# A change to a kernel

A Trainium2 kernel in raw Bass. Each change is traced through the code before it is run; then its result is given, and at the end why.

## The inputs

From the reference program:

~~~python
kernel_name = 'mk_xattn_seq_d2_seqx_r4_de43a6'
~~~

The reference program's inputs, by name, type and shape:

~~~text
x: float32 [16, 128, 256]
ctx_768: float32 [16, 128, 192]
L0_xattn_ln1_w: float32 [256]
L0_xattn_ln1_b: float32 [256]
L0_xattn_ln2_w: float32 [192]
L0_xattn_ln2_b: float32 [192]
L0_xattn_ln3_w: float32 [256]
L0_xattn_ln3_b: float32 [256]
L0_xattn_Wq: float32 [256, 256]
L0_xattn_Wkv: float32 [192, 512]
L0_xattn_Wproj: float32 [256, 256]
L0_xattn_bproj: float32 [256]
L0_xattn_W1: float32 [256, 1024]
L0_xattn_b1: float32 [1024]
L0_xattn_W2: float32 [1024, 256]
L0_xattn_b2: float32 [256]
L1_xattn_norm_w: float32 [256]
L1_xattn_wq: float32 [256, 256]
L1_xattn_wkv: float32 [192, 512]
L1_xattn_wout: float32 [256, 256]
~~~

## The kernel

This version passes the check below.

~~~python
import concourse.bass as bass
from concourse import mybir
from contextlib import ExitStack
fp32 = mybir.dt.float32
ALU = mybir.AluOpType
ACT = mybir.ActivationFunctionType
AX = mybir.AxisListType
NB, TOK, C1, C2, H = 16, 128, 256, 192, 16
HD = C1 // H
HID = 4 * C1
KT = C1 // 128
C2B = C2 - 128
NG = 4
GH = H // NG
MH = 128 // HD
VW = HD + 1
HM = HID // 128
NP = NB // 2
EPS = 1e-5
EPS_L2 = 1e-12
STEPS_A = NB + 4
STEPS_C = NB + 5
LOADED = 16
SCATTER = MH * LOADED
def known(n):
    return isinstance(n, int)
def ok(tile):
    return not known(tile) or 0 <= tile < NB
def wait(eng, sem, count):
    if not known(count) or count > 0:
        eng.wait_ge(sem, count)
def pipeline(eng, step, steps, peeled=6):
    for s in range(peeled):
        step(s // 2, s % 2)
    with eng.Fori(0, (NB - peeled) // 2) as i:
        for j in range(2):
            step(i + peeled // 2, j)
    for s in range(NB, steps):
        step(s // 2, s % 2)
def build(nc, x, ctx, ln1_w, ln1_b, ln2_w, ln2_b, ln3_w, ln3_b, Wq, Wkv, Wproj, bproj, W1, b1, W2, b2,
          norm_w, wq, wkv, wout, rope, out):
    es = ExitStack()
    with es:
        def sb(name, *shape):
            return es.enter_context(nc.sbuf_tensor(name, list(shape), fp32))
        def ps(name):
            return es.enter_context(nc.psum_tensor(name, [128, 512], fp32))
        def sem(name):
            return es.enter_context(nc.semaphore(name))
        ident = sb("ident", 128, 128)
        eps_t = sb("eps_t", 128, 2)
        minus_half = sb("minus_half", 128, 2 * H)
        x_all = sb("x_all", 128, NB, C1)
        ctx_in = sb("ctx_in", 128, 2, C2)
        xn = sb("xn", 128, 2, C1)
        yn = sb("yn", 128, 2, C2)
        inT = sb("inT", 128, 2, 4, TOK)
        qkT = sb("qkT", 128, 2, 4, TOK)
        kmask = sb("kmask", 128, 2, H, TOK)
        vals = sb("vals", 128, 2, H, VW)
        P = sb("P", 128, NG, 512)
        PT = sb("PT", 128, NG, 512)
        oT = sb("oT", 128, 512)
        on = sb("on", 128, C1)
        onT = sb("onT", 128, KT, TOK)
        row_sums_inv = sb("row_sums_inv", 128, H)
        row_max = sb("row_max", 128, NG, GH)
        stats = sb("stats", 128, 2, 12)
        wait_carrier = sb("wait_carrier", 128, 1)
        mean_var = sb("mean_var", 128, 2, 4)
        var_eps = sb("var_eps", 128, 2, 2)
        rstd = sb("rstd", 128, 2, 2)
        Wq_s = sb("Wq_s", 128, KT, C1)
        Wkv_s = sb("Wkv_s", 128, 2, 2 * C1)
        Wproj_s = sb("Wproj_s", 128, KT, C1)
        W1_s = sb("W1_s", 128, KT, HID)
        W2_s = sb("W2_s", 128, HM, C1)
        wq_s = sb("wq_s", 128, KT, C1)
        wkv_s = sb("wkv_s", 128, 2, 2 * C1)
        wout_s = sb("wout_s", 128, KT, C1)
        ln_cols = sb("ln_cols", 128, 7, KT)
        b1_cols = sb("b1_cols", 128, HM)
        b1_all = sb("b1_all", 128, HM)
        ln2b_wide = sb("ln2b_wide", 128, 2, 128)
        qk_bias = sb("qk_bias", 128, 4)
        v_bias = sb("v_bias", 128, C1)
        bproj_row = sb("bproj_row", 128, C1)
        b2_row = sb("b2_row", 128, C1)
        rope_t = sb("rope_t", 128, 2, HD)
        lnT = sb("lnT", 128, KT, 2 * TOK)
        hT = sb("hT", 128, HM, 2 * TOK)
        mean_sq = sb("mean_sq", 128, 2, 1)
        x_sq = sb("x_sq", 128, C1)
        rot_a = sb("rot_a", 128, 2 * C1)
        rot_b = sb("rot_b", 128, 2 * C1)
        rot = sb("rot", 128, 2, 2 * C1)
        rot_sq = sb("rot_sq", 128, 2 * C1)
        norm_sq = sb("norm_sq", 128, 2, 2 * H)
        norm_sq_min = sb("norm_sq_min", 128, 2, 2 * H)
        norm_inv = sb("norm_inv", 128, 2, 2 * H)
        qk_unit = sb("qk_unit", 128, 2 * C1)
        y_out = sb("y_out", 128, 2, C1)
        bank_s = [ps(f"bank_s{n}") for n in range(4)]
        bank_o = ps("bank_o")
        bank_y = ps("bank_y")
        bank_t = ps("bank_t")
        bank_qk = ps("bank_qk")
        in_loaded = [sem(f"in_loaded{j}") for j in range(2)]
        w_att_loaded, w_out_loaded, w_mlp_loaded, w_b1_loaded = sem("w_att"), sem("w_out"), sem("w_mlp"), sem("w_b1")
        const_ready, ident_ready, zero_ready = sem("const_ready"), sem("ident_ready"), sem("zero_ready")
        wide_ready, bias_mm, w_att_ready, w_mlp_ready = sem("wide_ready"), sem("bias_mm"), sem("w_att_ready"), sem("w_mlp_ready")
        def att_sems(n):
            names = ("stats_raw", "stats_ready", "var_ready", "rstd_ready", "norm_done", "in_transposed", "inT_ready",
                     "qk_mm", "qk_ready", "v_mm", "v_ready", "scores", "maxed", "shifted", "exped", "w_transposed",
                     "wT_ready", "av", "oT_ready", "o_back", "recip", "on_ready", "on_transposed", "onT_ready",
                     "proj_mm", "res_ready", "bias_added")
            return {k: sem(f"{n}_{k}") for k in names}
        A, C = att_sems("a"), att_sems("c")
        a_scattered = [sem(f"a_scattered{j}") for j in range(2)]
        c_scattered = [sem(f"c_scattered{j}") for j in range(2)]
        c_loaded = [sem(f"c_loaded{j}") for j in range(2)]
        c_stored = [sem(f"c_stored{j}") for j in range(2)]
        c_rope, c_turned, c_rot, c_rot_sq, c_norm_sq, c_norm_min, c_norm_inv, c_unit, c_unit_T = (
            sem(f"c_{k}") for k in ("rope", "turned", "rot", "rot_sq", "norm_sq", "norm_min", "norm_inv", "unit", "unit_T"))
        b_stats_raw, b_stats, b_var, b_rstd, b_norm, b_bias, b_T, b_lnT, b_w1, b_gelu, b_w2, b_x = (
            sem(f"b_{k}") for k in ("stats_raw", "stats", "var", "rstd", "norm", "bias", "T", "lnT", "w1", "gelu", "w2", "x"))
        block = es.enter_context(nc.Block())
        def tile_of(t):
            return x_all[:, bass.ds(t, 1), :].rearrange("p b c -> p (b c)")
        def heads(ap, n=H):
            return ap.rearrange("p (h d) -> p h d", h=n)
        def each(col, n, width):
            return col.unsqueeze(2).broadcast_to([128, n, width])
        @block.sync
        def _(sp):
            def load_in(t, j, loaded):
                if loaded is in_loaded:
                    sp.dma_start(tile_of(t), x[bass.ds(t, 1)].rearrange("b p c -> p (b c)")).then_inc(loaded[j], LOADED)
                sp.dma_start(ctx_in[:, j, :], ctx[bass.ds(t, 1)].rearrange("b p c -> p (b c)")).then_inc(loaded[j], LOADED)
            def scatter(j, scattered):
                for h in range(MH):
                    r = slice(HD * h, HD * h + HD)
                    sp.dma_start(kmask[r, j, h:H:MH, :], qkT[r, j, 2:4, :]).then_inc(scattered[j], LOADED)
            for j in range(2):
                load_in(j, j, in_loaded)
            sp.dma_start(Wkv_s[:, 0, :], Wkv[0:128, :]).then_inc(w_att_loaded, LOADED)
            sp.dma_start(Wkv_s[0:C2B, 1, :], Wkv[128:C2, :]).then_inc(w_att_loaded, LOADED)
            sp.dma_start(Wq_s[:, :, :], Wq.rearrange("(t p) n -> p t n", p=128)).then_inc(w_att_loaded, LOADED)
            sp.dma_start(Wproj_s[:, :, :], Wproj.rearrange("(t p) n -> p t n", p=128)).then_inc(w_out_loaded, LOADED)
            sp.dma_start(bproj_row[:, :], bproj.unsqueeze(0).broadcast_to([128, C1])).then_inc(w_out_loaded, LOADED)
            sp.dma_start(b2_row[:, :], b2.unsqueeze(0).broadcast_to([128, C1])).then_inc(w_out_loaded, LOADED)
            sp.dma_start(W1_s[:, :, :], W1.rearrange("(t p) n -> p t n", p=128)).then_inc(w_mlp_loaded, LOADED)
            sp.dma_start(W2_s[:, :, :], W2.rearrange("(t p) n -> p t n", p=128)).then_inc(w_mlp_loaded, LOADED)
            sp.dma_start(wq_s[:, :, :], wq.rearrange("(t p) n -> p t n", p=128)).then_inc(w_mlp_loaded, LOADED)
            sp.dma_start(wkv_s[:, 0, :], wkv[0:128, :]).then_inc(w_mlp_loaded, LOADED)
            sp.dma_start(wkv_s[0:C2B, 1, :], wkv[128:C2, :]).then_inc(w_mlp_loaded, LOADED)
            sp.dma_start(wout_s[:, :, :], wout.rearrange("(t p) n -> p t n", p=128)).then_inc(w_mlp_loaded, LOADED)
            sp.wait_ge(zero_ready, 3)
            def step_a(p, j):
                s = 2 * p + j
                if ok(s + 2):
                    sp.wait_ge(A["norm_done"], 2 * s + 2)
                    load_in(s + 2, j, in_loaded)
                if ok(s - 1):
                    sp.wait_ge(A["qk_ready"], s)
                    scatter(1 - j, a_scattered)
            def step_c(p, j):
                s = 2 * p + j
                if ok(s + 2):
                    sp.wait_ge(C["in_transposed"], s + 1)
                    load_in(s + 2, j, c_loaded)
                if ok(s - 2):
                    sp.wait_ge(c_unit_T, s - 1)
                    scatter(j, c_scattered)
                if ok(s - 5):
                    sp.wait_ge(C["res_ready"], s - 4)
                    sp.dma_start(out[bass.ds(s - 5, 1)].rearrange("b p c -> p (b c)"), y_out[:, 1 - j, :])\
                        .then_inc(c_stored[1 - j], LOADED)
            def run(step, steps):
                for s in range(6):
                    step(s // 2, s % 2)
                with sp.Fori(0, (NB - 8) // 2) as i:
                    for j in range(2):
                        step(i + 3, j)
                for s in range(NB - 2, steps):
                    step(s // 2, s % 2)
            run(step_a, STEPS_A)
            sp.wait_ge(A["norm_done"], 2 * NB)
            for j in range(2):
                load_in(j, j, c_loaded)
            run(step_c, STEPS_C)
            for j in range(2):
                sp.wait_ge(c_stored[j], NP * LOADED)
        @block.gpsimd
        def _(pool):
            nc.gpsimd.memset(ident[:, :], 0.0).then_inc(ident_ready, 1)
            nc.gpsimd.memset(minus_half[:, :], -0.5).then_inc(const_ready, 1)
            nc.gpsimd.memset(eps_t[:, :], EPS).then_inc(const_ready, 1)
            pool.wait_ge(ident_ready, 1)
            nc.gpsimd.affine_select(out=ident[:, :], in_=ident[:, :], compare_op=ALU.not_equal, fill=1.0, base=0,
                                    pattern=[[-1, 128]], channel_multiplier=1).then_inc(ident_ready, 1)
            for j in range(2):
                nc.gpsimd.memset(kmask[:, j, :, :], 0.0).then_inc(zero_ready, 1)
            nc.gpsimd.memset(vals[:, :, :, :], 1.0).then_inc(zero_ready, 1)
            def step_a(p, j):
                t = 2 * p + j
                if ok(t):
                    pool.wait_ge(A["stats_ready"], 2 * t + 2)
                    nc.gpsimd.tensor_tensor(var_eps[:, j, :], mean_var[:, j, 1:4:2], eps_t[:, :], ALU.add)\
                        .then_inc(A["var_ready"], 1)
                    pool.wait_ge(A["var_ready"], t + 1)
                    nc.gpsimd.tensor_tensor(rstd[:, j, :], var_eps[:, j, :], minus_half[:, 0:2], ALU.pow)\
                        .then_inc(A["rstd_ready"], 1)
                    pool.wait_ge(A["norm_done"], 2 * t + 2)
                    nc.gpsimd.tensor_tensor(tile_of(t), tile_of(t), bproj_row[:, :], ALU.add)\
                        .then_inc(A["bias_added"], 1)
            pool.wait_ge(const_ready, 2)
            pool.wait_ge(w_out_loaded, 3 * LOADED)
            pipeline(pool, step_a, STEPS_A)
            def norm_b(p):
                pool.wait_ge(b_stats, 2 * p + 2)
                nc.gpsimd.tensor_tensor(var_eps[:, :, 0], mean_var[:, :, 1], eps_t[:, :], ALU.add).then_inc(b_var, 1)
                pool.wait_ge(b_var, p + 1)
                nc.gpsimd.tensor_tensor(rstd[:, :, 0], var_eps[:, :, 0], minus_half[:, 0:2], ALU.pow).then_inc(b_rstd, 1)
                pool.wait_ge(b_norm, 2 * p + 2)
                for j in range(2):
                    nc.gpsimd.tensor_tensor(tile_of(2 * p + j), tile_of(2 * p + j), b2_row[:, :], ALU.add).then_inc(b_bias, 1)
            norm_b(0)
            with pool.Fori(0, NP - 1) as i:
                norm_b(i + 1)
            def step_c(p, j):
                t = 2 * p + j
                if ok(t):
                    pool.wait_ge(C["stats_ready"], t + 1)
                    nc.gpsimd.tensor_tensor(var_eps[:, j, 0:1], mean_sq[:, j, :], eps_t[:, 0:1], ALU.add)\
                        .then_inc(C["var_ready"], 1)
                    pool.wait_ge(C["var_ready"], t + 1)
                    nc.gpsimd.tensor_tensor(rstd[:, j, 0:1], var_eps[:, j, 0:1], minus_half[:, 0:1], ALU.pow)\
                        .then_inc(C["rstd_ready"], 1)
                if ok(t - 1):
                    pool.wait_ge(c_norm_min, t)
                    nc.gpsimd.tensor_tensor(norm_inv[:, 1 - j, :], norm_sq_min[:, 1 - j, :], minus_half[:, :], ALU.pow)\
                        .then_inc(c_norm_inv, 1)
            pipeline(pool, step_c, STEPS_C)
        @block.scalar
        def _(act):
            for n, v in enumerate((ln1_w, ln1_b, ln2_w, ln2_b)):
                if n < 2:
                    act.dma_start(ln_cols[:, n, :], v.rearrange("(t p) -> p t", p=128), allow_slow_non_contiguous=True).then_inc(w_att_loaded, LOADED)
                else:
                    act.dma_start(ln_cols[:, n, 0:1], v[0:128].unsqueeze(1)).then_inc(w_att_loaded, LOADED)
                    act.dma_start(ln_cols[0:C2B, n, 1:2], v[128:C2].unsqueeze(1)).then_inc(w_att_loaded, LOADED)
            for n, v in enumerate((ln3_w, ln3_b, norm_w)):
                act.dma_start(ln_cols[:, 4 + n, :], v.rearrange("(t p) -> p t", p=128), allow_slow_non_contiguous=True).then_inc(w_b1_loaded, LOADED)
            act.dma_start(b1_cols[:, :], b1.rearrange("(t p) -> p t", p=128), allow_slow_non_contiguous=True).then_inc(w_b1_loaded, LOADED)
            act.dma_start(rope_t[:, :, :], rope).then_inc(w_b1_loaded, LOADED)
            def inputs_T(t, j, S):
                act.wait_ge(S["in_transposed"], t + 1)
                wait(act, S["v_mm"], t - 1)
                nc.scalar.activation(inT[:, j, 0:3, :], bank_t[:, 0:3 * TOK].rearrange("p (a b) -> p a b", a=3), ACT.Copy)\
                    .then_inc(S["inT_ready"], 1)
                nc.scalar.activation(inT[0:C2B, j, 3, :], bank_t[0:C2B, 3 * TOK:], ACT.Copy).then_inc(S["inT_ready"], 1)
            def out_T(f, S):
                act.wait_ge(S["av"], NG * f + NG)
                wait(act, S["o_back"], f)
                nc.scalar.activation(oT[:, :], bank_o[:, :], ACT.Copy).then_inc(S["oT_ready"], 1)
            def on_T(f, S):
                act.wait_ge(S["on_transposed"], f + 1)
                wait(act, S["proj_mm"], f)
                nc.scalar.activation(onT[:, :, :], bank_y[:, 0:C1].rearrange("p (a b) -> p a b", a=KT), ACT.Copy)\
                    .then_inc(S["onT_ready"], 1)
            def step_a(p, j):
                s = 2 * p + j
                a = s - 2
                def exp(g):
                    if ok(a):
                        act.wait_ge(A["shifted"], NG * a + g + 1)
                        nc.scalar.activation(P[:, g, :], P[:, g, :], ACT.Exp, scale=HD ** -0.5).then_inc(A["exped"], 1)
                def weights_T(tile, g):
                    if ok(tile):
                        c = NG * tile + g
                        act.wait_ge(A["w_transposed"], c + 1)
                        wait(act, A["av"], c - 3)
                        nc.scalar.activation(PT[:, g, :], bank_s[2 + g % 2][:, :], ACT.Copy).then_inc(A["wT_ready"], 1)
                if ok(s - 4):
                    on_T(s - 4, A)
                weights_T(a - 1, 2)
                exp(0)
                weights_T(a - 1, 3)
                exp(1)
                if ok(s):
                    inputs_T(s, j, A)
                weights_T(a, 0)
                if ok(a - 1):
                    out_T(a - 1, A)
                exp(2)
                weights_T(a, 1)
                exp(3)
            pipeline(act, step_a, STEPS_A)
            def lnT_b(p, later):
                act.wait_ge(b_T, p + 1)
                if later:
                    act.wait_ge(b_w1, 4 * p)
                nc.scalar.activation(lnT[:, :, :], bank_t[:, :].rearrange("p (a b) -> p a b", a=KT), ACT.Copy)\
                    .then_inc(b_lnT, 1)
            def gelu_b(p, later):
                for u in range(4):
                    act.wait_ge(b_w1, 4 * p + u + 1)
                    if later and u == 0:
                        act.wait_ge(b_w2, 2 * p)
                    for k in range(2):
                        m = 2 * u + k
                        last = nc.scalar.activation(hT[:, m, :], bank_s[u][:, 256 * k:256 * k + 256], ACT.Gelu,
                                                    bias=b1_all[:, m:m + 1])
                    last.then_inc(b_gelu, 1)
            act.wait_ge(w_mlp_ready, 3)
            lnT_b(0, False)
            gelu_b(0, False)
            with act.Fori(0, NP - 1) as i:
                lnT_b(i + 1, True)
                gelu_b(i + 1, True)
            def step_c(p, j):
                s = 2 * p + j
                a = s - 3
                def exp(g):
                    if ok(a):
                        c = NG * a + g
                        act.wait_ge(C["scores"], c + 1)
                        wait(act, C["av"], c - 3)
                        nc.scalar.activation(PT[:, g, :], bank_s[g][:, :], ACT.Exp, scale=HD ** 0.5).then_inc(C["exped"], 1)
                exp(0)
                if ok(a - 1):
                    out_T(a - 1, C)
                exp(1)
                if ok(s - 1):
                    act.wait_ge(c_rot, s)
                    wait(act, c_norm_sq, s - 1)
                    nc.scalar.activation(rot_sq[:, :], rot[:, 1 - j, :], ACT.Square).then_inc(c_rot_sq, 1)
                exp(2)
                if ok(s - 2):
                    act.wait_ge(c_turned, s - 1)
                    wait(act, C["scores"], NG * (s - 3))
                    wait(act, c_scattered[j], SCATTER * (p - 1))
                    nc.scalar.activation(qkT[:, j, :, :], bank_qk[:, :].rearrange("p (a b) -> p a b", a=4), ACT.Copy)\
                        .then_inc(c_unit_T, 1)
                if ok(s):
                    inputs_T(s, j, C)
                exp(3)
                if ok(a - 1):
                    on_T(a - 1, C)
            pipeline(act, step_c, STEPS_C)
        @block.tensor
        def _(pe):
            mm = nc.tensor.matmul
            pe.wait_ge(w_att_loaded, 9 * LOADED)
            pe.wait_ge(wide_ready, 2)
            rows = (128, C2B)
            for m in range(KT):
                for k in range(KT):
                    mm(bank_qk[:, m:m + 1], Wq_s[:, k, 128 * m:128 * m + 128], ln_cols[:, 1, k:k + 1],
                       start=k == 0, stop=k == KT - 1)
            for m in range(KT):
                for k, r in enumerate(rows):
                    mm(bank_qk[:, 2 + m:3 + m], Wkv_s[0:r, k, 128 * m:128 * m + 128], ln_cols[0:r, 3, k:k + 1],
                       start=k == 0, stop=k == 1)
            for k, r in enumerate(rows):
                last = mm(bank_t[:, 0:C1], ln2b_wide[0:r, k, :], Wkv_s[0:r, k, C1:], start=k == 0, stop=k == 1)
            last.then_inc(bias_mm, 1)
            pe.wait_ge(w_mlp_loaded, 6 * LOADED)
            pe.wait_ge(w_b1_loaded, 5 * LOADED)
            for m in range(HM):
                for k in range(KT):
                    last = mm(bank_y[:, m:m + 1], W1_s[:, k, 128 * m:128 * m + 128], ln_cols[:, 5, k:k + 1],
                              start=k == 0, stop=k == KT - 1)
            last.then_inc(bias_mm, 1)
            pe.wait_ge(w_att_ready, 4)
            pe.wait_ge(w_mlp_ready, 3)
            pe.wait_ge(ident_ready, 2)
            def inputs_T(j, xs, ys, S):
                for k in range(KT):
                    nc.tensor.transpose(bank_t[:, 128 * k:128 * k + 128], xs[:, j, 128 * k:128 * k + 128], ident[:, :])
                nc.tensor.transpose(bank_t[:, 256:384], ys[:, j, 0:128], ident[:, :])
                nc.tensor.transpose(bank_t[0:C2B, 384:512], ys[:, j, 128:C2], ident[:, :]).then_inc(S["in_transposed"], 1)
            def values(j, w, S):
                for k, r in enumerate(rows):
                    last = mm(bank_t[:, 0:C1], inT[0:r, j, 2 + k, :], w[0:r, k, C1:], start=k == 0, stop=k == 1)
                last.then_inc(S["v_mm"], 1)
            def weighted(a, g, j, S):
                if not ok(a):
                    return
                pe.wait_ge(S["wT_ready"] if S is A else S["exped"], NG * a + g + 1)
                if g == 0:
                    pe.wait_ge(S["v_ready"], a + 1)
                    wait(pe, S["oT_ready"], a)
                for r in range(GH):
                    last = mm(bank_o[32 * r:32 * r + VW, 128 * g:128 * g + 128], vals[:, j, GH * g + r, :],
                              PT[:, g, 128 * r:128 * r + 128], start=True, stop=True)
                last.then_inc(S["av"], 1)
            def back(f, S):
                if ok(f):
                    pe.wait_ge(S["oT_ready"], f + 1)
                    wait(pe, S["res_ready"], f)
                    for g in range(NG):
                        last = nc.tensor.transpose(bank_y[:, 128 * g:128 * g + 128], oT[:, 128 * g:128 * g + 128], ident[:, :])
                    last.then_inc(S["o_back"], 1)
            def normed_T(f, S):
                if ok(f):
                    pe.wait_ge(S["on_ready"], f + 1)
                    for k in range(KT):
                        last = nc.tensor.transpose(bank_y[:, 128 * k:128 * k + 128], on[:, 128 * k:128 * k + 128], ident[:, :])
                    last.then_inc(S["on_transposed"], 1)
            def project(f, w, S):
                if ok(f):
                    pe.wait_ge(S["onT_ready"], f + 1)
                    for k in range(KT):
                        last = mm(bank_y[:, 0:C1], onT[:, k, :], w[:, k, :], start=k == 0, stop=k == KT - 1)
                    last.then_inc(S["proj_mm"], 1)
            def step_a(p, j):
                s = 2 * p + j
                a, i = s - 2, 1 - j
                def score(g):
                    if ok(a):
                        c = NG * a + g
                        if g == 0:
                            pe.wait_ge(A["qk_ready"], a + 1)
                            pe.wait_ge(a_scattered[j], SCATTER * p)
                        wait(pe, A["shifted"], c - 1)
                        mm(bank_s[g % 2][:, :], qkT[:, j, g // 2, :], kmask[:, j, GH * g:GH * g + GH, :],
                           start=True, stop=True).then_inc(A["scores"], 1)
                def weights_T(tile, g):
                    if ok(tile):
                        c = NG * tile + g
                        pe.wait_ge(A["exped"], c + 1)
                        wait(pe, A["wT_ready"], c - 1)
                        for r in range(GH):
                            last = nc.tensor.transpose(bank_s[2 + g % 2][:, 128 * r:128 * r + 128],
                                                       P[:, g, 128 * r:128 * r + 128], ident[:, :])
                        last.then_inc(A["w_transposed"], 1)
                score(0)
                normed_T(s - 4, A)
                weights_T(a - 1, 2)
                if ok(s - 1):
                    pe.wait_ge(A["inT_ready"], 2 * s)
                    wait(pe, A["qk_ready"], s - 1)
                    for m in range(KT):
                        for k in range(KT):
                            mm(bank_qk[:, 128 * m:128 * m + 128], Wq_s[:, k, 128 * m:128 * m + 128], inT[:, i, k, :],
                               start=k == 0, stop=k == KT - 1)
                weighted(a - 1, 1, i, A)
                score(1)
                if ok(s - 1):
                    for m in range(KT):
                        for k, r in enumerate(rows):
                            last = mm(bank_qk[:, 256 + 128 * m:384 + 128 * m], Wkv_s[0:r, k, 128 * m:128 * m + 128],
                                      inT[0:r, i, 2 + k, :], start=k == 0, stop=k == 1)
                    last.then_inc(A["qk_mm"], 1)
                weights_T(a - 1, 3)
                project(s - 4, Wproj_s, A)
                weighted(a - 1, 2, i, A)
                score(2)
                if ok(s):
                    pe.wait_ge(A["norm_done"], 2 * s + 2)
                    wait(pe, A["v_ready"], s - 1)
                    inputs_T(j, xn, yn, A)
                weights_T(a, 0)
                weighted(a - 1, 3, i, A)
                score(3)
                weights_T(a, 1)
                if ok(s - 1):
                    wait(pe, A["inT_ready"], 2 * s + 2 if ok(s) else 2 * s)
                    values(i, Wkv_s, A)
                back(a - 1, A)
                weighted(a, 0, j, A)
            pe.wait_ge(w_out_loaded, 3 * LOADED)
            pipeline(pe, step_a, STEPS_A)
            pe.wait_ge(A["v_ready"], NB)
            pe.wait_ge(A["shifted"], NG * NB)
            pe.wait_ge(A["wT_ready"], NG * NB)
            pe.wait_ge(A["oT_ready"], NB)
            pe.wait_ge(A["res_ready"], NB)
            def turn_b(p):
                pe.wait_ge(b_norm, 2 * p + 2)
                for k in range(KT):
                    for j in range(2):
                        n = 2 * k + j
                        last = nc.tensor.transpose(bank_t[:, 128 * n:128 * n + 128], xn[:, j, 128 * k:128 * k + 128], ident[:, :])
                last.then_inc(b_T, 1)
            def up_b(p, later):
                pe.wait_ge(b_lnT, p + 1)
                for u in range(4):
                    if later:
                        pe.wait_ge(b_gelu, 4 * p + u - 3)
                    for m in (2 * u, 2 * u + 1):
                        for k in range(KT):
                            last = mm(bank_s[u][:, 256 * (m % 2):256 * (m % 2) + 256], W1_s[:, k, 128 * m:128 * m + 128],
                                      lnT[:, k, :], start=k == 0, stop=k == KT - 1)
                    last.then_inc(b_w1, 1)
            def down_b(p, later):
                for j, bank in enumerate((bank_o, bank_y)):
                    if later:
                        pe.wait_ge(b_x, 2 * p + j - 1)
                    for m in range(HM):
                        if j == 0 and m % 2 == 0:
                            pe.wait_ge(b_gelu, 4 * p + m // 2 + 1)
                        last = mm(bank[:, 0:C1], hT[:, m, 128 * j:128 * j + 128], W2_s[:, m, :], start=m == 0, stop=m == HM - 1)
                    last.then_inc(b_w2, 1)
            turn_b(0)
            up_b(0, False)
            turn_b(1)
            down_b(0, False)
            with pe.Fori(0, NP - 2) as i:
                up_b(i + 1, True)
                turn_b(i + 2)
                down_b(i + 1, True)
            up_b(NP - 1, True)
            down_b(NP - 1, True)
            pe.wait_ge(b_x, NB)
            pe.wait_ge(b_gelu, 4 * NP)
            def step_c(p, j):
                s = 2 * p + j
                a, i = s - 3, 1 - j
                def score(g):
                    if ok(a):
                        c = NG * a + g
                        if g == 0:
                            pe.wait_ge(c_unit_T, a + 1)
                            pe.wait_ge(c_scattered[i], SCATTER * (p if j else p - 1))
                        wait(pe, C["exped"], c - 3)
                        for r in range(GH):
                            last = mm(bank_s[g][:, 128 * r:128 * r + 128], kmask[:, i, GH * g + r, :], qkT[:, i, g // 2, :],
                                      start=True, stop=True)
                        last.then_inc(C["scores"], 1)
                score(0)
                project(s - 5, wout_s, C)
                weighted(a - 1, 3, j, C)
                if ok(s - 1):
                    pe.wait_ge(C["inT_ready"], 2 * s)
                    wait(pe, c_unit_T, s - 2)
                    for k in range(KT):
                        mm(bank_qk[:, 0:C1], inT[:, i, k, :], wq_s[:, k, :], start=k == 0, stop=k == KT - 1)
                    for k, r in enumerate(rows):
                        last = mm(bank_qk[:, C1:], inT[0:r, i, 2 + k, :], wkv_s[0:r, k, 0:C1], start=k == 0, stop=k == 1)
                    last.then_inc(C["qk_mm"], 1)
                score(1)
                if ok(s - 2):
                    wait(pe, C["inT_ready"], 2 * s if ok(s - 1) else 2 * s - 2)
                    values(j, wkv_s, C)
                weighted(a, 0, i, C)
                back(a - 1, C)
                score(2)
                weighted(a, 1, i, C)
                if ok(s - 2):
                    pe.wait_ge(c_unit, s - 1)
                    wait(pe, c_rope, 2 * s if ok(s - 1) else 2 * s - 2)
                    for n in range(4):
                        last = nc.tensor.transpose(bank_qk[:, 128 * n:128 * n + 128], qk_unit[:, 128 * n:128 * n + 128], ident[:, :])
                    last.then_inc(c_turned, 1)
                if ok(s):
                    pe.wait_ge(C["norm_done"], s + 1)
                    pe.wait_ge(c_loaded[j], LOADED * (p + 1))
                    wait(pe, C["v_ready"], s - 1)
                    inputs_T(j, xn, ctx_in, C)
                score(3)
                normed_T(a - 1, C)
                weighted(a, 2, i, C)
            pipeline(pe, step_c, STEPS_C)
        @block.vector
        def _(dve):
            v = nc.vector
            v.memset(bank_o[:, :], 0.0).then_inc(wide_ready, 1)
            dve.wait_ge(w_att_loaded, 9 * LOADED)
            for k, r in enumerate((128, C2B)):
                last = v.tensor_copy(ln2b_wide[0:r, k, :], ln_cols[0:r, 3, k:k + 1].broadcast_to([r, 128]))
            last.then_inc(wide_ready, 1)
            dve.wait_ge(bias_mm, 1)
            v.tensor_copy(qk_bias[:, :], bank_qk[:, 0:4]).then_inc(w_att_ready, 1)
            v.tensor_copy(v_bias[:, :], bank_t[:, 0:C1]).then_inc(w_att_ready, 1)
            for k in range(KT):
                last = v.tensor_scalar(Wq_s[:, k, :], Wq_s[:, k, :], ln_cols[:, 0, k:k + 1], None, ALU.mult)
            last.then_inc(w_att_ready, 1)
            for k, r in enumerate((128, C2B)):
                last = v.tensor_scalar(Wkv_s[0:r, k, :], Wkv_s[0:r, k, :], ln_cols[0:r, 2, k:k + 1], None, ALU.mult)
            last.then_inc(w_att_ready, 1)
            dve.wait_ge(bias_mm, 2)
            v.tensor_tensor(b1_all[:, :], bank_y[:, 0:HM], b1_cols[:, :], ALU.add).then_inc(w_mlp_ready, 1)
            for k in range(KT):
                last = v.tensor_scalar(W1_s[:, k, :], W1_s[:, k, :], ln_cols[:, 4, k:k + 1], None, ALU.mult)
            last.then_inc(w_mlp_ready, 1)
            for k in range(KT):
                last = v.tensor_scalar(wq_s[:, k, :], wq_s[:, k, :], ln_cols[:, 6, k:k + 1], None, ALU.mult)
            last.then_inc(w_mlp_ready, 1)
            def values(t, j, S):
                dve.wait_ge(S["v_mm"], t + 1)
                wait(dve, S["av"], NG * (t - 1))
                if S is A:
                    v.tensor_tensor(vals[:, j, :, 0:HD], heads(bank_t[:, 0:C1]), heads(v_bias[:, :]), ALU.add)\
                        .then_inc(S["v_ready"], 1)
                else:
                    v.tensor_copy(vals[:, j, :, 0:HD], heads(bank_t[:, 0:C1])).then_inc(S["v_ready"], 1)
            def normalise_heads(f, S):
                o = bank_y[:, :].rearrange("p (h d) -> p h d", h=H)
                dve.wait_ge(S["o_back"], f + 1)
                v.reciprocal(row_sums_inv[:, :], o[:, :, HD]).then_inc(S["recip"], 1)
                dve.wait_ge(S["recip"], f + 1)
                wait(dve, S["on_transposed"], f)
                v.tensor_tensor(heads(on[:, :]), o[:, :, 0:HD], each(row_sums_inv[:, :], H, HD), ALU.mult)\
                    .then_inc(S["on_ready"], 1)
            def step_a(p, j):
                s = 2 * p + j
                a, i = s - 2, 1 - j
                def shift(g):
                    if ok(a):
                        c = NG * a + g
                        sc = heads(bank_s[g % 2][:, :], GH)
                        dve.wait_ge(A["scores"], c + 1)
                        v.tensor_reduce(row_max[:, g, :], sc, AX.X, ALU.max).then_inc(A["maxed"], 1)
                        dve.wait_ge(A["maxed"], c + 1)
                        wait(dve, A["w_transposed"], c - 3)
                        v.tensor_tensor(heads(P[:, g, :], GH), sc, each(row_max[:, g, :], GH, TOK), ALU.subtract)\
                            .then_inc(A["shifted"], 1)
                if ok(s):
                    dve.wait_ge(in_loaded[j], 2 * LOADED * (p + 1))
                    v.bn_stats(stats[:, j, 0:6], tile_of(s)).then_inc(A["stats_raw"], 1)
                    v.bn_stats(stats[:, j, 6:12], ctx_in[:, j, :]).then_inc(A["stats_raw"], 1)
                    dve.wait_ge(A["stats_raw"], 2 * s + 2)
                    v.tensor_copy(wait_carrier[:, :], stats[:, j, 0:1])
                    v.bn_aggr(mean_var[:, j, 0:2], stats[:, j, 0:6]).then_inc(A["stats_ready"], 1)
                    v.bn_aggr(mean_var[:, j, 2:4], stats[:, j, 6:12]).then_inc(A["stats_ready"], 1)
                shift(0)
                shift(1)
                if ok(s):
                    dve.wait_ge(A["stats_ready"], 2 * s + 2)
                    dve.wait_ge(A["rstd_ready"], s + 1)
                    wait(dve, A["in_transposed"], s - 1)
                    v.tensor_scalar(xn[:, j, :], tile_of(s), mean_var[:, j, 0:1], rstd[:, j, 0:1],
                                    ALU.subtract, ALU.mult).then_inc(A["norm_done"], 1)
                    v.tensor_scalar(yn[:, j, :], ctx_in[:, j, :], mean_var[:, j, 2:3], rstd[:, j, 1:2],
                                    ALU.subtract, ALU.mult).then_inc(A["norm_done"], 1)
                if ok(s - 1):
                    dve.wait_ge(A["qk_mm"], s)
                    wait(dve, A["scores"], NG * (s - 2))
                    wait(dve, a_scattered[i], SCATTER * (p if j else p - 1) - SCATTER * j)
                    v.tensor_tensor(qkT[:, i, :, :], bank_qk[:, :].rearrange("p (a b) -> p a b", a=4),
                                    each(qk_bias[:, :], 4, TOK), ALU.add).then_inc(A["qk_ready"], 1)
                shift(2)
                if ok(s - 4):
                    dve.wait_ge(A["proj_mm"], s - 3)
                    dve.wait_ge(A["bias_added"], s - 3)
                    v.tensor_tensor(tile_of(s - 4), tile_of(s - 4), bank_y[:, 0:C1], ALU.add).then_inc(A["res_ready"], 1)
                shift(3)
                if ok(s - 1):
                    values(s - 1, i, A)
                if ok(a - 1):
                    normalise_heads(a - 1, A)
            dve.wait_ge(w_att_ready, 4)
            dve.wait_ge(zero_ready, 3)
            pipeline(dve, step_a, STEPS_A)
            dve.wait_ge(A["res_ready"], NB)
            dve.wait_ge(A["in_transposed"], NB)
            def norm_b(p, later):
                for j in range(2):
                    v.bn_stats(stats[:, j, 0:6], tile_of(2 * p + j)).then_inc(b_stats_raw, 1)
                dve.wait_ge(b_stats_raw, 2 * p + 2)
                v.tensor_copy(wait_carrier[:, :], stats[:, 0, 0:1])
                for j in range(2):
                    v.bn_aggr(mean_var[:, j, 0:2], stats[:, j, 0:6]).then_inc(b_stats, 1)
                dve.wait_ge(b_stats, 2 * p + 2)
                dve.wait_ge(b_rstd, p + 1)
                if later:
                    dve.wait_ge(b_T, p)
                for j in range(2):
                    v.tensor_scalar(xn[:, j, :], tile_of(2 * p + j), mean_var[:, j, 0:1], rstd[:, j, 0:1],
                                    ALU.subtract, ALU.mult).then_inc(b_norm, 1)
            def res_b(p):
                for j, bank in enumerate((bank_o, bank_y)):
                    dve.wait_ge(b_w2, 2 * p + j + 1)
                    dve.wait_ge(b_bias, 2 * p + j + 1)
                    v.tensor_tensor(tile_of(2 * p + j), tile_of(2 * p + j), bank[:, 0:C1], ALU.add).then_inc(b_x, 1)
            norm_b(0, False)
            with dve.Fori(0, NP - 1) as i:
                norm_b(i + 1, True)
                res_b(i)
            res_b(NP - 1)
            dve.wait_ge(b_x, NB)
            dve.wait_ge(b_T, NP)
            def step_c(p, j):
                s = 2 * p + j
                i = 1 - j
                if ok(s):
                    v.scalar_tensor_tensor(x_sq[:, :], tile_of(s), 1.0 / C1, tile_of(s), ALU.mult, ALU.mult,
                                           accum_out=mean_sq[:, j, :]).then_inc(C["stats_ready"], 1)
                if ok(s - 5):
                    dve.wait_ge(C["proj_mm"], s - 4)
                    wait(dve, c_stored[i], LOADED * (p - 2 if j else p - 3))
                    v.tensor_tensor(y_out[:, i, :], tile_of(s - 5), bank_y[:, 0:C1], ALU.add).then_inc(C["res_ready"], 1)
                if ok(s - 1):
                    dve.wait_ge(C["qk_mm"], s)
                    cos = rope_t[:, 0, :].unsqueeze(1).broadcast_to([128, 2 * H, HD])
                    sin = rope_t[:, 1, :].rearrange("p (s d) -> p s d", s=2).unsqueeze(1).broadcast_to([128, 2 * H, 2, HD // 2])
                    swapped = bank_qk[:, :].rearrange("p (h s d) -> p h s d", s=2, d=HD // 2)[:, :, ::-1, :]
                    v.tensor_tensor(heads(rot_a[:, :], 2 * H), heads(bank_qk[:, :], 2 * H), cos, ALU.mult).then_inc(c_rope, 1)
                    v.tensor_tensor(rot_b[:, :].rearrange("p (h s d) -> p h s d", s=2, d=HD // 2), swapped, sin, ALU.mult)\
                        .then_inc(c_rope, 1)
                    dve.wait_ge(c_rope, 2 * s)
                    v.tensor_tensor(rot[:, i, :], rot_a[:, :], rot_b[:, :], ALU.add).then_inc(c_rot, 1)
                if ok(s):
                    dve.wait_ge(C["stats_ready"], s + 1)
                    dve.wait_ge(C["rstd_ready"], s + 1)
                    wait(dve, C["in_transposed"], s - 1)
                    v.tensor_scalar(xn[:, j, :], tile_of(s), rstd[:, j, 0:1], None, ALU.mult).then_inc(C["norm_done"], 1)
                if ok(s - 2):
                    values(s - 2, j, C)
                    dve.wait_ge(c_norm_inv, s - 1)
                    wait(dve, c_turned, s - 2)
                    v.tensor_tensor(heads(qk_unit[:, :], 2 * H), heads(rot[:, j, :], 2 * H),
                                    each(norm_inv[:, j, :], 2 * H, HD), ALU.mult).then_inc(c_unit, 1)
                if ok(s - 1):
                    dve.wait_ge(c_rot_sq, s)
                    v.tensor_reduce(norm_sq[:, i, :], heads(rot_sq[:, :], 2 * H), AX.X, ALU.add).then_inc(c_norm_sq, 1)
                    dve.wait_ge(c_norm_sq, s)
                    v.tensor_scalar(norm_sq_min[:, i, :], norm_sq[:, i, :], EPS_L2 ** 2, None, ALU.max).then_inc(c_norm_min, 1)
                if ok(s - 4):
                    normalise_heads(s - 4, C)
            pipeline(dve, step_c, STEPS_C, peeled=8)
_INS = ['x', 'ctx_768', 'L0_xattn_ln1_w', 'L0_xattn_ln1_b', 'L0_xattn_ln2_w', 'L0_xattn_ln2_b', 'L0_xattn_ln3_w',
        'L0_xattn_ln3_b', 'L0_xattn_Wq', 'L0_xattn_Wkv', 'L0_xattn_Wproj', 'L0_xattn_bproj', 'L0_xattn_W1',
        'L0_xattn_b1', 'L0_xattn_W2', 'L0_xattn_b2', 'L1_xattn_norm_w', 'L1_xattn_wq', 'L1_xattn_wkv', 'L1_xattn_wout']
def kernel(**inputs):
    import numpy as np
    import concourse.bacc as bacc
    from concourse.bass_utils import run_bass_kernel_spmd
    nc = bacc.Bacc("TRN2", target_bir_lowering=False, num_devices=1)
    arrays, args = {}, []
    for name in _INS:
        a = np.ascontiguousarray(inputs[name])
        arrays[f"in_{name}"] = a
        args.append(nc.dram_tensor(f"in_{name}", a.shape, mybir.dt.from_np(a.dtype), kind="ExternalInput").ap())
    inv_freq = 1.0 / 10000.0 ** (np.arange(0, HD, 2, dtype=np.float32) / HD)
    angles = np.einsum('i,j->ij', np.arange(TOK, dtype=np.float32), inv_freq)
    rope = np.stack([np.cos(np.concatenate([angles, angles], -1)),
                     np.concatenate([-np.sin(angles), np.sin(angles)], -1)], 1).astype(np.float32)
    arrays["in_rope"] = rope
    args.append(nc.dram_tensor("in_rope", rope.shape, fp32, kind="ExternalInput").ap())
    out = nc.dram_tensor("out_0", (NB, TOK, C1), fp32, kind="ExternalOutput").ap()
    build(nc, *args, out)
    r = run_bass_kernel_spmd(nc, [arrays], core_ids=[0])
    return r.results[0]["out_0"]
~~~

## The check

Each version is built for the chip and then run in the instruction-level simulator with its race detector on. The run must end, and the outputs must be finite and agree with the reference within bounds. A version can fail by a data race, a semaphore race, a deadlock, NaN or inf, wrong values, a read of memory that it has not written, or a refusal by the build. The simulator fills memory that was never written with NaN and refuses most reads of bytes that still belong to an earlier tile. The race detector takes semaphore waits and drains, with what follows from them, as order. Queue order serves between TensorE's matmuls and transposes, except in the row-tile case below; on another engine it does not order a compute instruction's write after an earlier compute instruction's read, whatever the distance. It also counts as data races, when nothing orders them, two engines on one PSUM bank and 32-partition quadrant, reads included; two matmuls from different row tiles of one tiling mode into one bank and quadrant; and two Pool instructions in which different Q7 cores both read or both write the same 16 partitions, the cores being counted from each operand's start partition. A wait on an engine's compute instruction covers its earlier compute instructions. Most reads of SBUF or PSUM bytes last written under another tensor's name are refused, padding included.

## Change 1, to the kernel above

~~~diff
--- before.py
+++ after.py
@@ -21,7 +21,7 @@
 STEPS_A = NB + 4
 STEPS_C = NB + 5
 LOADED = 16
-SCATTER = MH * LOADED
+QUARTERS = 4
 def known(n):
     return isinstance(n, int)
 def ok(tile):
@@ -38,7 +38,7 @@
     for s in range(NB, steps):
         step(s // 2, s % 2)
 def build(nc, x, ctx, ln1_w, ln1_b, ln2_w, ln2_b, ln3_w, ln3_b, Wq, Wkv, Wproj, bproj, W1, b1, W2, b2,
-          norm_w, wq, wkv, wout, rope, out):
+          norm_w, wq, wkv, wout, rope, halves, out):
     es = ExitStack()
     with es:
         def sb(name, *shape):
@@ -86,6 +86,7 @@
         v_bias = sb("v_bias", 128, C1)
         bproj_row = sb("bproj_row", 128, C1)
         b2_row = sb("b2_row", 128, C1)
+        halves_t = sb("halves_t", 128, 2)
         rope_t = sb("rope_t", 128, 2, HD)
         lnT = sb("lnT", 128, KT, 2 * TOK)
         hT = sb("hT", 128, HM, 2 * TOK)
@@ -116,8 +117,7 @@
                      "proj_mm", "res_ready", "bias_added")
             return {k: sem(f"{n}_{k}") for k in names}
         A, C = att_sems("a"), att_sems("c")
-        a_scattered = [sem(f"a_scattered{j}") for j in range(2)]
-        c_scattered = [sem(f"c_scattered{j}") for j in range(2)]
+        a_masked, a_masked_pool, c_masked = sem("a_masked"), sem("a_masked_pool"), sem("c_masked")
         c_loaded = [sem(f"c_loaded{j}") for j in range(2)]
         c_stored = [sem(f"c_stored{j}") for j in range(2)]
         c_rope, c_turned, c_rot, c_rot_sq, c_norm_sq, c_norm_min, c_norm_inv, c_unit, c_unit_T = (
@@ -131,16 +131,16 @@
             return ap.rearrange("p (h d) -> p h d", h=n)
         def each(col, n, width):
             return col.unsqueeze(2).broadcast_to([128, n, width])
+        def masked(j, quarter, half):
+            r = slice(32 * quarter, 32 * quarter + 32)
+            first = 2 * quarter + half
+            return kmask[r, j, first:H:MH, :], qkT[r, j, 2:4, :], halves_t[r, half:half + 1]
         @block.sync
         def _(sp):
             def load_in(t, j, loaded):
                 if loaded is in_loaded:
                     sp.dma_start(tile_of(t), x[bass.ds(t, 1)].rearrange("b p c -> p (b c)")).then_inc(loaded[j], LOADED)
                 sp.dma_start(ctx_in[:, j, :], ctx[bass.ds(t, 1)].rearrange("b p c -> p (b c)")).then_inc(loaded[j], LOADED)
-            def scatter(j, scattered):
-                for h in range(MH):
-                    r = slice(HD * h, HD * h + HD)
-                    sp.dma_start(kmask[r, j, h:H:MH, :], qkT[r, j, 2:4, :]).then_inc(scattered[j], LOADED)
             for j in range(2):
                 load_in(j, j, in_loaded)
             sp.dma_start(Wkv_s[:, 0, :], Wkv[0:128, :]).then_inc(w_att_loaded, LOADED)
@@ -155,23 +155,16 @@
             sp.dma_start(wkv_s[:, 0, :], wkv[0:128, :]).then_inc(w_mlp_loaded, LOADED)
             sp.dma_start(wkv_s[0:C2B, 1, :], wkv[128:C2, :]).then_inc(w_mlp_loaded, LOADED)
             sp.dma_start(wout_s[:, :, :], wout.rearrange("(t p) n -> p t n", p=128)).then_inc(w_mlp_loaded, LOADED)
-            sp.wait_ge(zero_ready, 3)
             def step_a(p, j):
                 s = 2 * p + j
                 if ok(s + 2):
                     sp.wait_ge(A["norm_done"], 2 * s + 2)
                     load_in(s + 2, j, in_loaded)
-                if ok(s - 1):
-                    sp.wait_ge(A["qk_ready"], s)
-                    scatter(1 - j, a_scattered)
             def step_c(p, j):
                 s = 2 * p + j
                 if ok(s + 2):
                     sp.wait_ge(C["in_transposed"], s + 1)
                     load_in(s + 2, j, c_loaded)
-                if ok(s - 2):
-                    sp.wait_ge(c_unit_T, s - 1)
-                    scatter(j, c_scattered)
                 if ok(s - 5):
                     sp.wait_ge(C["res_ready"], s - 4)
                     sp.dma_start(out[bass.ds(s - 5, 1)].rearrange("b p c -> p (b c)"), y_out[:, 1 - j, :])\
@@ -211,11 +204,21 @@
                     pool.wait_ge(A["var_ready"], t + 1)
                     nc.gpsimd.tensor_tensor(rstd[:, j, :], var_eps[:, j, :], minus_half[:, 0:2], ALU.pow)\
                         .then_inc(A["rstd_ready"], 1)
+                if ok(t - 1):
+                    pool.wait_ge(A["qk_ready"], t)
+                    for q in range(QUARTERS):
+                        o, keys, ones = masked(1 - j, q, 1)
+                        last = nc.gpsimd.tensor_tensor(o, keys, ones.unsqueeze(2).broadcast_to([32, KT, TOK]), ALU.mult)
+                    last.then_inc(a_masked_pool, 1)
+                    pool.wait_ge(a_masked_pool, t)
+                if ok(t):
                     pool.wait_ge(A["norm_done"], 2 * t + 2)
                     nc.gpsimd.tensor_tensor(tile_of(t), tile_of(t), bproj_row[:, :], ALU.add)\
                         .then_inc(A["bias_added"], 1)
             pool.wait_ge(const_ready, 2)
             pool.wait_ge(w_out_loaded, 3 * LOADED)
+            pool.wait_ge(w_b1_loaded, 6 * LOADED)
+            pool.wait_ge(zero_ready, 3)
             pipeline(pool, step_a, STEPS_A)
             def norm_b(p):
                 pool.wait_ge(b_stats, 2 * p + 2)
@@ -254,6 +257,7 @@
                 act.dma_start(ln_cols[:, 4 + n, :], v.rearrange("(t p) -> p t", p=128), allow_slow_non_contiguous=True).then_inc(w_b1_loaded, LOADED)
             act.dma_start(b1_cols[:, :], b1.rearrange("(t p) -> p t", p=128), allow_slow_non_contiguous=True).then_inc(w_b1_loaded, LOADED)
             act.dma_start(rope_t[:, :, :], rope).then_inc(w_b1_loaded, LOADED)
+            act.dma_start(halves_t[:, :], halves).then_inc(w_b1_loaded, LOADED)
             def inputs_T(t, j, S):
                 act.wait_ge(S["in_transposed"], t + 1)
                 wait(act, S["v_mm"], t - 1)
@@ -340,7 +344,7 @@
                 if ok(s - 2):
                     act.wait_ge(c_turned, s - 1)
                     wait(act, C["scores"], NG * (s - 3))
-                    wait(act, c_scattered[j], SCATTER * (p - 1))
+                    wait(act, c_masked, s - 2)
                     nc.scalar.activation(qkT[:, j, :, :], bank_qk[:, :].rearrange("p (a b) -> p a b", a=4), ACT.Copy)\
                         .then_inc(c_unit_T, 1)
                 if ok(s):
@@ -367,7 +371,7 @@
                 last = mm(bank_t[:, 0:C1], ln2b_wide[0:r, k, :], Wkv_s[0:r, k, C1:], start=k == 0, stop=k == 1)
             last.then_inc(bias_mm, 1)
             pe.wait_ge(w_mlp_loaded, 6 * LOADED)
-            pe.wait_ge(w_b1_loaded, 5 * LOADED)
+            pe.wait_ge(w_b1_loaded, 6 * LOADED)
             for m in range(HM):
                 for k in range(KT):
                     last = mm(bank_y[:, m:m + 1], W1_s[:, k, 128 * m:128 * m + 128], ln_cols[:, 5, k:k + 1],
@@ -423,7 +427,8 @@
                         c = NG * a + g
                         if g == 0:
                             pe.wait_ge(A["qk_ready"], a + 1)
-                            pe.wait_ge(a_scattered[j], SCATTER * p)
+                            pe.wait_ge(a_masked, a + 1)
+                            pe.wait_ge(a_masked_pool, a + 1)
                         wait(pe, A["shifted"], c - 1)
                         mm(bank_s[g % 2][:, :], qkT[:, j, g // 2, :], kmask[:, j, GH * g:GH * g + GH, :],
                            start=True, stop=True).then_inc(A["scores"], 1)
@@ -524,7 +529,7 @@
                         c = NG * a + g
                         if g == 0:
                             pe.wait_ge(c_unit_T, a + 1)
-                            pe.wait_ge(c_scattered[i], SCATTER * (p if j else p - 1))
+                            pe.wait_ge(c_masked, a + 1)
                         wait(pe, C["exped"], c - 3)
                         for r in range(GH):
                             last = mm(bank_s[g][:, 128 * r:128 * r + 128], kmask[:, i, GH * g + r, :], qkT[:, i, g // 2, :],
@@ -547,14 +552,14 @@
                     values(j, wkv_s, C)
                 weighted(a, 0, i, C)
                 back(a - 1, C)
-                score(2)
-                weighted(a, 1, i, C)
                 if ok(s - 2):
                     pe.wait_ge(c_unit, s - 1)
                     wait(pe, c_rope, 2 * s if ok(s - 1) else 2 * s - 2)
                     for n in range(4):
                         last = nc.tensor.transpose(bank_qk[:, 128 * n:128 * n + 128], qk_unit[:, 128 * n:128 * n + 128], ident[:, :])
                     last.then_inc(c_turned, 1)
+                score(2)
+                weighted(a, 1, i, C)
                 if ok(s):
                     pe.wait_ge(C["norm_done"], s + 1)
                     pe.wait_ge(c_loaded[j], LOADED * (p + 1))
@@ -639,9 +644,14 @@
                 if ok(s - 1):
                     dve.wait_ge(A["qk_mm"], s)
                     wait(dve, A["scores"], NG * (s - 2))
-                    wait(dve, a_scattered[i], SCATTER * (p if j else p - 1) - SCATTER * j)
+                    wait(dve, a_masked_pool, s - 2)
                     v.tensor_tensor(qkT[:, i, :, :], bank_qk[:, :].rearrange("p (a b) -> p a b", a=4),
                                     each(qk_bias[:, :], 4, TOK), ALU.add).then_inc(A["qk_ready"], 1)
+                    dve.wait_ge(A["qk_ready"], s)
+                    for q in range(QUARTERS):
+                        o, keys, ones = masked(i, q, 0)
+                        last = v.tensor_scalar(o, keys, ones, None, ALU.mult)
+                    last.then_inc(a_masked, 1)
                 shift(2)
                 if ok(s - 4):
                     dve.wait_ge(A["proj_mm"], s - 3)
@@ -709,7 +719,6 @@
                     wait(dve, C["in_transposed"], s - 1)
                     v.tensor_scalar(xn[:, j, :], tile_of(s), rstd[:, j, 0:1], None, ALU.mult).then_inc(C["norm_done"], 1)
                 if ok(s - 2):
-                    values(s - 2, j, C)
                     dve.wait_ge(c_norm_inv, s - 1)
                     wait(dve, c_turned, s - 2)
                     v.tensor_tensor(heads(qk_unit[:, :], 2 * H), heads(rot[:, j, :], 2 * H),
@@ -719,6 +728,14 @@
                     v.tensor_reduce(norm_sq[:, i, :], heads(rot_sq[:, :], 2 * H), AX.X, ALU.add).then_inc(c_norm_sq, 1)
                     dve.wait_ge(c_norm_sq, s)
                     v.tensor_scalar(norm_sq_min[:, i, :], norm_sq[:, i, :], EPS_L2 ** 2, None, ALU.max).then_inc(c_norm_min, 1)
+                if ok(s - 2):
+                    values(s - 2, j, C)
+                    dve.wait_ge(c_unit_T, s - 1)
+                    for q in range(QUARTERS):
+                        for half in range(2):
+                            o, keys, ones = masked(j, q, half)
+                            last = v.tensor_scalar(o, keys, ones, None, ALU.mult)
+                    last.then_inc(c_masked, 1)
                 if ok(s - 4):
                     normalise_heads(s - 4, C)
             pipeline(dve, step_c, STEPS_C, peeled=8)
@@ -741,6 +758,9 @@
                      np.concatenate([-np.sin(angles), np.sin(angles)], -1)], 1).astype(np.float32)
     arrays["in_rope"] = rope
     args.append(nc.dram_tensor("in_rope", rope.shape, fp32, kind="ExternalInput").ap())
+    halves = np.repeat(np.tile(np.eye(2, dtype=np.float32), (4, 1)), HD, 0)
+    arrays["in_halves"] = halves
+    args.append(nc.dram_tensor("in_halves", halves.shape, fp32, kind="ExternalInput").ap())
     out = nc.dram_tensor("out_0", (NB, TOK, C1), fp32, kind="ExternalOutput").ap()
     build(nc, *args, out)
     r = run_bass_kernel_spmd(nc, [arrays], core_ids=[0])
~~~

### Trace

1. The diff, hunk by hunk.
- `SCATTER` is replaced by `QUARTERS = 4`.
- New input `halves` and SBUF tensor `halves_t` [128, 2].
- `a_scattered` and `c_scattered` are replaced by `a_masked`, `a_masked_pool` and `c_masked`.
- `masked(j, quarter, half)` returns 32-partition views of `kmask`, `qkT` and `halves_t`.
- Sync loses `scatter`, its waits and the wait on `zero_ready`.
- Pool `step_a` gains four multiplies for half 1, two waits around them and two waits before the loop.
- Scalar loads `halves_t` on `w_b1_loaded` and waits on `c_masked`.
- Tensor: `w_b1_loaded` goes to 96, the score waits change, and in phase C `score(2)` and `weighted(a, 1)` move behind the `bank_qk` transposes.
- Vector phase A gains four multiplies for half 0. In phase C `values` moves later and eight multiplies follow it.
- The host builds `halves`.

2. Values. `np.tile(eye(2), (4, 1))` is 8×2, and repeating by 16 gives 128×2. Rows 32q..32q+15 hold (1, 0) and rows 32q+16..32q+31 hold (0, 1). For q=1, half=1: `first` = 3, so heads 3 and 11 are written on partitions 32..63, with keys on 48..63 and zeros on 32..47. The old scatter put heads 3 and 11 on rows 48..63. The contents match.

3. Operands. All three views start at partition 32q and live in SBUF, so Pool touches no PSUM. Vector's scalar lies in the same quadrant as its input. Output and input are both [32, 2, 128]. `halves_t` costs 8 bytes per partition.

4. Who writes `halves_t` before its first read? Scalar issues 3 + 1 + 1 + 1 = 6 DMAs on `w_b1_loaded`, 96 in total, and both waits use `6 * LOADED`. Pool waits directly. Vector waits on `bias_mm` 2, which Tensor raises after its own wait for 96. Both engines also wait on `zero_ready` 3 before writing `kmask`, which replaces the removed Sync wait.

5. Phase A, `qkT` and `kmask`. Vector step s writes `qkT` slot i for tile s-1. The slot's earlier readers belong to tile s-3.
- At s=3, `scores` ≥ 4 means tile 0's scores are done. Tensor issued those only after `a_masked` ≥ 1 and `a_masked_pool` ≥ 1, so both sets of mask reads precede the overwrite.
- Vector's multiplies follow `dve.wait_ge(A["qk_ready"], s)`. Pool's follow `qk_ready` t.
- Both `kmask` writes therefore come after the old scores, and halves 0 and 1 write different heads.
- At s=16, `scores` ≥ 56 and `a_masked_pool` ≥ 14 are both reachable.

6. Phase A, a cycle? Pool step t raises `rstd_ready` t+1 before it waits on `qk_ready` t. Vector step t needs `rstd_ready` t+1 and `qk_mm` t. Tensor step t first needs `a_masked` and `a_masked_pool` at t-1, both raised in step t-1. Every wait points backward.

7. Phase C, order. Vector step s masks tile s-2 into slot j after `c_unit_T` s-1. Scalar raises that after `scores` ≥ 4(s-3), so tile s-4's reads of the slot are done. Scalar's `qkT` write waits on `c_masked` s-2, which covers the reads for tile s-4. At s=3 Tensor waits on `c_masked` 1, raised in Vector step 2.

The moved `values` reads `bank_t` after `v_mm` s-1. Tensor's `inputs_T` still waits on `v_ready` s-1, and Scalar's read of that bank follows `in_transposed` s+1. The `qk_unit` multiply keeps `c_norm_inv` and `c_turned`, which order its own operands.

8. Phase C, a cycle? Vector's wait on `c_unit_T` s-1 needs Scalar's `exp(2)`, which needs `score(2)`. That now follows the transposes, which need `c_unit` s-1 and `c_rope` 2s. Vector raises both earlier in step s. `back` needs `res_ready` s-4, raised near the start of the step. `normed_T` comes after all of this. The chain ends without a loop.

9. Pool neighbours. The check counts two Pool instructions as a race when different Q7 cores both read or both write the same 16 partitions, with cores counted from each operand's start partition. The Trainium skill, "GPSIMD Engine Reference", warns that consecutive Pool instructions are no barrier between cores. A multiply for q=1 has core 0 on partitions 32..47. A 128-partition instruction has core 2 there. Each pairing of a multiply with a full-width instruction therefore needs an order.
- The four multiplies cover disjoint partitions, and across steps they use the same cores.
- The memsets are covered by `pool.wait_ge(zero_ready, 3)`.
- The following bias add is covered by `pool.wait_ge(a_masked_pool, t)`.
- The `rstd` power of step t: Vector waits on `rstd_ready` t+1 before it raises `qk_ready` t, so it is ordered for t = 1..15.
- The bias add of step t-1: `pool.wait_ge(A["var_ready"], t + 1)` waits on a later Pool instruction and covers it for t = 1..15.

10. The last trip, t=16. `ok(16)` is false, so the `var_ready` block is skipped. The previous Pool instruction is the bias add of tile 15, which raises `bias_added` to 16. The only wait before the multiplies is `qk_ready` 16.

Does that imply `bias_added` 16? Vector raises `qk_ready` 16 in step 16. Its last waits on Pool before that point are `bias_added` 12 and `rstd_ready` 16 in step 15, and `a_masked_pool` 14. Through Tensor's `score(0)` in step 16 and `qk_mm` 16 it also inherits `a_masked_pool` 15. All of these are Pool instructions issued before the tile 15 add. `bias_added` 16 is first awaited in Vector step 19.

Steps 6..15 run in `Fori` and step 16 is peeled after it, with no drain printed between them. The add reads and writes `x_all` on partitions 32..47 with core 2, while the q=1 multiply reads `qkT` and writes `kmask` there with core 0. The same holds for q=2 and q=3. The bytes differ, but the rule as worded goes by partitions and counts read against read. Nothing orders the pair.

11. Weighing. Values, operand legality, first writes, semaphore counts and both deadlock questions close on printed lines. One fault remains: at t=16 of Pool phase A the 32-partition multiplies for quarters 1 to 3 are unordered against the full-width bias add of tile 15. The missing order does not depend on the schedule. It would go unreported only if the detector limits the core rule to shared bytes, or if the loop exit orders the pair. The forecast is a data race reported near the end of phase A.

Verdict before the run: it fails with a data race (chance of passing: 35 in 100).

### Result

The version failed with a data race.

~~~text
RaceCondition: Serialization hazard (Pool instruction with Q7 core 2 reading SBUF partitions 32-47 then Pool instruction with Q7 core 0 reading SBUF partitions 32-47): the earlier instruction is Pool instruction #120 and engine Pool is only synchronized with Pool instructions through #119 when the current instruction issues; two Q7 cores both reading, or both writing, the same 16 SBUF partitions at the same time can corrupt data and hang the Pool engine (seen on trn2 hardware). Make the Pool engine wait for the earlier instruction's completion before it issues the current one.
Earlier instruction:
I-357 :  PL TensorTensor out=[dt.float32@x_all_set:R[Pool_tmp_362][[4096, 128], [1, 256]]] in=[dt.float32@x_all_set:R[Pool_tmp_362][[4096, 128], [1, 256]], dt.float32@bproj_row_set:[[256, 128], [1, 256]]] op=AluOpType.add  update:S[a_bias_added]++1
Current instruction:
I-368 :  PL TensorTensor out=[dt.float32@kmask_set+133504:[[4096, 32], [1024, 2], [1, 128]]] in=[dt.float32@qkT_set+33536:[[1024, 32], [1, 256]], dt.float32@halves_t_set+65:[[2, 32], [0, 2], [0, 128]]] op=AluOpType.mult 
~~~

## Trying a fix

Step 10 found this. I-357 is the tile 15 add signalling `a_bias_added`; I-368 is the q=1 multiply at t=16. Its `kmask` offset 133504 is 32*4096 + 2048 + 3*128: partition 32, slot 1, head 3. Pool is synchronized only through #119. A wait for `bias_added` t must precede the multiplies.

~~~diff
--- before.py
+++ after.py
@@ -207,4 +207,5 @@
                 if ok(t - 1):
                     pool.wait_ge(A["qk_ready"], t)
+                    pool.wait_ge(A["bias_added"], t)
                     for q in range(QUARTERS):
                         o, keys, ones = masked(1 - j, q, 1)
~~~

Before step t's multiplies Pool has issued exactly t bias adds, so `bias_added` t is reachable and at t=16 covers the tile 15 add. In steps 1 to 15 the wait repeats an order already held. Later full-width work follows `a_masked_pool` 16. No new increment or buffer appears, and the wait depends only on earlier Pool work. The remaining risk is a fault in phase C, such as the reordered masks, that the first report hid; its waits recount cleanly. Chance of passing: 88 in 100.

The patched version passed the check.

The pass confirms that the wait on `bias_added` orders tile 15's add before the multiplies at t=16, and that the first report hid no other fault the check finds; the patched version was not run on a chip. The patch cures the fault. In steps 1 to 15 it repeats order already held. It gives up only the overlap of that last add with the t=16 multiplies, of which the q=0 multiply alone did not need the order.

## Why change 1 failed

The rule comes from the message: two Q7 cores may not both read, or both write, the same 16 partitions unordered. It reports corruption and hangs on trn2.

The same add stood in the passing kernel. There every Pool instruction started at partition 0, so each partition kept one core, and no completion wait was needed on this account.

The trace in hindsight. Step 10 decided it, with the cores and partitions supplied by step 9; step 10 and those cores hold. Step 9 is too wide where it says that each pairing of a multiply with a full-width instruction needs an order: the q=0 multiply starts at partition 0, so its cores 0 and 1 are on the same partitions as in a full-width instruction. Only quarters 1 to 3 need the order, as step 11 says.

The absence of a printed drain left the `Fori` exit open in step 10. The result settles both doubts of step 11: the detector applies the core rule to different tensors on the same partitions, and the loop exit did not order the pair. The trace named no second fault, and the pass of the patched version showed none.

To carry over. When the operands of two Pool instructions start at different partitions, so that different Q7 cores both read or both write the same 16 partitions, find a completion wait or an explicit drain that orders the two, even on different tensors. Test the first and last pipeline steps separately, because an `ok(...)` guard can skip the wait that orders the middle trips.
